# A change to a kernel

A Trainium2 kernel in raw Bass. Each change is traced through the code before it is run; then its result is given, and at the end why.

## The inputs

From the reference program:

~~~python
kernel_name = 'mk_gnn_preln_d4_gnn_r8_9b9afd'
~~~

The reference program's inputs, by name, type and shape:

~~~text
x: float32 [1250, 512]
src: int32 [20000]
dst: int32 [20000]
L0_gnn_W_l: float32 [512, 512]
L0_gnn_b_l: float32 [512]
L0_gnn_W_r: float32 [512, 512]
L0_gnn_gamma: float32 [512]
L0_gnn_beta: float32 [512]
L1_gnn_norm1_g: float32 [512]
L1_gnn_norm1_b: float32 [512]
L1_gnn_norm2_g: float32 [512]
L1_gnn_norm2_b: float32 [512]
L1_gnn_W_conv: float32 [512, 512]
L1_gnn_b_conv: float32 [512]
L1_gnn_Wq: float32 [512, 512]
L1_gnn_Wk: float32 [512, 512]
L1_gnn_Wv: float32 [512, 512]
L1_gnn_Wo: float32 [512, 512]
L1_gnn_proj: float32 [256, 64]
L2_gnn_Ws: float32 [8, 512, 64]
L2_gnn_Wb: float32 [8, 64]
L2_gnn_a_w: float32 [8, 128]
L2_gnn_a_b: float32 [8]
L3_gnn_W: float32 [512, 1536]
~~~

## The kernel

This version passes the check below. Parts that the changes do not touch are left out, as marked.

~~~python
from contextlib import ExitStack
import concourse.bass as bass
from concourse import mybir
ALU = mybir.AluOpType
ACT = mybir.ActivationFunctionType
AX = mybir.AxisListType.X
F32, BF16, F16 = mybir.dt.float32, mybir.dt.bfloat16, mybir.dt.float16
I32, I16 = mybir.dt.int32, mybir.dt.int16
RMAX = bass.bass_isa.ReduceOp.max
N, E, D = 1250, 20000, 512
TILES, ROWS = 10, 125
KD = D // 128
# ... lines 13 to 15 left out
H, DH = 8, 64
# ... lines 17 to 34 left out
QUAD = 4
# ... lines 36 to 51 left out
def gnn_program(nc, a, out, layers=4):
    ctx = ExitStack()
    with ctx:
# ... lines 55 to 62 left out
        cntT = sb("cntT", [128, TILES, N], I16)
# ... lines 64 to 71 left out
        c16 = sb("c16", [128, 2 * H])
# ... lines 73 to 145 left out
        G = 13750
# ... lines 147 to 167 left out
        cntT_16 = [[region(o, [N], F16) for o in base] for base in (
# ... lines 169 to 171 left out
        wv = region(G, [KD, D])
        qf = region(G + 2048, [H, PB * MPERF])
        attn = region(G + 6144, [PB, D])
        attnT = region(G + 7168, [KD, NPERF])
        sq = [region(o, [KD * NPERF]) for o in (G + 11264, G + 12348)]
        kf = region(G + 6144, [H, PB * MPERF])
        qkT = [region(o, [KD * NPERF]) for o in (G + 10240, G + 13372)]
        qfT = [region((G, G + 11264)[h // 4] + PB * NPERF * (h % 4), [PB * NPERF]) for h in range(H)]
        v_perf = region(G + 16800, [PB, H, VA])
        kv_perf = region(5120, [H, PB, VA])
        h_gat = region(G + 6250, [TILES, D])
        ln_hi = region(0, [TILES, N], BF16)
        ln_lo = cntT[:, :, :].bitcast(F16)
        ln_row = [region(o, [N]) for o in (11250, 5000)]
        none_row = [region(12500 + 625 * i, [N], BF16) for i in range(2)]
        v_gat = region(G + 5000, [TILES, H, VA])
        w_gat = region(G + 12700, [KD, H, DH])
        a_rows = region(G + 8750, [H, 2 * DH])
        wb_row = region(G + 16000, [H, DH])
        prod = region(G + 7500, [H, DH])
        ab_row = region(G + 18050, [H])
        tb_rows = region(G + 16800, [N])
        b_bc = [region(G + 1250 * i, [N]) for i in range(2)]
        t_bc = [region(G + 2500 + 1250 * i, [N]) for i in range(2)]
        junk = region(G + 16512, [N], BF16)
        ring = [region(6250 + 1250 * i, [N]) for i in range(RINGS)]
        o_rows = region(12500, [N])
        mask = cnt[:, :, :].bitcast(BF16)
        hT3 = region(5120, [KD, N])
        w_k, w_q, w_v = [region(10120 + 2048 * i, [KD, D]) for i in range(3)]
        k_hi, k_lo, q_hi, q_lo = [region(o, [KD, N], F16) for o in (0, 2500, 21504, 24004)]
        v_pair = region(16384, [TILES, H, 2, DH], F16)
        q_both, k_both, k_rest = [[region(10120 + 1875 * b + 625 * i, [N], F16) for b in range(2)] for i in range(3)]
        o_sum = [region(13870 + 250 * i, [2 * ROWS]) for i in range(2)]
        turned = [region(5120 + 2500 * i, [TILES, 4, ROWS], F16) for i in range(2)]
        row3 = [region(26504 + 1250 * i, [N]) for i in range(ROWS3)]
        log_last = region(AW - N, [N])
        def log_tile(t):
            if t == TILES - 1:
                return log_last
            return (cnt, cntT)[t // HEAD_HALF][:, :, :].rearrange("p t n -> p (t n)").bitcast(F32)[:, N * (t % HEAD_HALF):N * (t % HEAD_HALF) + N]
        psW = [ctx.enter_context(nc.psum_tensor(f"wide{i}", [128, 1536], F32)) for i in range(2)]
        small = ctx.enter_context(nc.psum_tensor("small", [128, 1024], F32))
        psS = [small[:, 0:512], small[:, 512:1024]]
        def shift_ps(h):
            return psW[1][0:3 * TILES, 1024:1024 + ROWS] if h == 0 else small[0:3 * TILES, 384:384 + ROWS]
        turned_a = psW[1][0:ROWS, 0:1024].rearrange("p (b c) -> p b c", b=2)[:, :, 0:4 * ROWS].rearrange("p b (c i) -> p b c i", i=ROWS)
        turned_b = psW[1][0:ROWS, 1024:1024 + 2 * ROWS].rearrange("p (c i) -> p c i", i=ROWS)
        def bank(i):
            if i in (2, 3):
                return psS[i - 2]
            w, b = {0: (1, 0), 1: (1, 1), 4: (0, 2), 5: (0, 0), 6: (0, 1), 7: (1, 2)}[i]
            return psW[w][:, 512 * b:512 * b + 512]
# ... lines 225 to 233 stand in the diff
                "p u (t d) -> p u t d", d=VA)
        names = """ident_set w_gat_in sel_set x_in edges_in vec_in w_in wv_in wo_in edges_f32 edges_turned
# ... lines 236 to 242 stand in the diff
            atT_out o_full  conv_full conv_out wx_full wx_out wa_made c_full
            c_out rows_full rows_out rows_kept cols_turned cols_out gat_w_in ln_made none_made hi_made lo_made2 bb0_in bb1_in
            tb0_in tb1_in max2_made shift_made shift_turned shift_row shift_kept shift_lo_in shift_hi_in masked2
            relu2_made z2_made exp2_made used2 acc2_full acc2_out turned2 ones_set acc_read proj3_full proj3_1 proj3_out v3_full v3_hi v3_out
            stack0_set stack1_set w_maxed w_spread fit_set log_set score3_full score3_read max3_made exp3_made turned3a turned3b
            hi3a hi3b lo3a lo3b pv3_full o3_out folded3 waits_taken var_ready root_out dve_done stored phase_done pool_done""".split()
        S = {n: sem(n) for n in names}
        block = ctx.enter_context(nc.Block())
        class Order:
            def __init__(self, eng, semaphore):
                self.eng, self.sem, self.base, self.n = eng, semaphore, 0, 0
            def __call__(self, ins):
                self.n += 1
                ins.then_inc(self.sem, 1)
                self.eng.wait_ge(self.sem, self.base + self.n)
        def phase_end(eng, n):
            eng.drain().then_inc(S["phase_done"], 1)
            eng.wait_ge(S["phase_done"], 5 * n)
        def after(eng, signal, count):
            if not isinstance(count, int) or count > 0:
                eng.wait_ge(S[signal], count)
        def split_cols(eng, done, dst, rest, src):
            part = [dst[:, i, :] if len(dst.shape) == 3 else dst[:, :, i, :] for i in range(3)]
            done(eng.tensor_copy(part[0], src))
            done(eng.tensor_tensor(rest, src, part[0], ALU.subtract))
            done(eng.tensor_copy(part[1], rest))
            return eng.tensor_tensor(part[2], rest, part[1], ALU.subtract)
        def shift_of(eng, done, h):
            s, w = (lift[0:ROWS, i, :] for i in range(2))
            eng.wait_ge(S["max2_made"], TILES * (h + 1))
            if h == 1:
                eng.wait_ge(S["shift_made"], 1)
            done(eng.tensor_tensor(s, tcol[0:ROWS, h, :], b_max[0:ROWS, h % 2, :], ALU.add))
            done(eng.tensor_scalar(s, s, 0.8, 0.0, ALU.mult, ALU.max))
            done(eng.tensor_scalar(w, b_max[0:ROWS, h % 2, :], -0.2, None, ALU.mult))
            done(eng.tensor_tensor(w, w, s, ALU.subtract))
            if h >= 1:
                eng.wait_ge(S["shift_turned"], h)
            split_cols(eng, done, parts[0:ROWS, :, :], split_rest[0:ROWS, :], w).then_inc(S["shift_made"], 1)
        def has_big_count(eng):
            return eng.value_load(bounds_i[0:1, 3 * TILES:3 * TILES + 1], min_val=0, max_val=1)
        @block.sync
        def _(sp):
            col = "(k p) -> p k"
            sp.dma_start(e_raw[0:GROUPS, 0, :], a["dst"].rearrange("(p e) -> p e", p=GROUPS)).then_inc(S["edges_in"], 16)
            sp.dma_start(e_raw[0:GROUPS, 1, :], a["src"].rearrange("(p e) -> p e", p=GROUPS)).then_inc(S["edges_in"], 16)
            rows = "(k p) n -> p k n"
            sp.dma_start(w_nat[0], a["L0_gnn_W_l"].rearrange(rows, p=128)).then_inc(S["w_in"], 16)
            sp.dma_start(w_nat[1], a["L0_gnn_W_r"].rearrange(rows, p=128)).then_inc(S["w_in"], 16)
            for t in range(0, TILES, 5):
                sp.dma_start(x_nm[0:ROWS, t:t + 5, :], a["x"].rearrange("(t p) f -> p t f", p=ROWS)[:, t:t + 5, :]).then_inc(S["x_in"], 16)
            with nc.allow_non_contiguous_dma(reason="feature vectors as columns, 4 bytes a partition"):
                for i, name in enumerate(["L0_gnn_b_l", "L0_gnn_gamma", "L0_gnn_beta", "L1_gnn_norm1_g",
# ... lines 296 to 313 left out
            sp.dma_start(ab_row, a["L2_gnn_a_b"].partition_broadcast(128)).then_inc(S["gat_w_in"], 16)
            phase_end(sp, 4)
            def sources_in(h):
                sp.dma_start(b_bc[h % 2], rows_kept[H + h, :].partition_broadcast(128)).then_inc(S[f"bb{h % 2}_in"], 16)
            def targets_in(h):
                sp.dma_start(t_bc[h % 2], rows_kept[h, :].partition_broadcast(128)).then_inc(S[f"tb{h % 2}_in"], 16)
            def shift_in(h, signal, lo, hi):
                parts3 = shift_kept[h, :].rearrange("(r i) -> r i", r=3)
                sp.dma_start(ln_hi[ROWS:128, lo:hi, :], parts3.unsqueeze(1).to_broadcast([3, hi - lo, N])).then_inc(S[signal], 16)
            sp.wait_ge(S["rows_out"], 1)
            sp.dma_start(rows_kept, tb_rows[0:2 * H, :]).then_inc(S["rows_kept"], 16)
            sp.wait_ge(S["rows_kept"], 16)
            for h in range(2):
                sources_in(h)
            for h in range(2):
                targets_in(h)
            for h in range(H):
                sp.wait_ge(S["shift_row"], h + 1)
                sp.dma_start(shift_kept[h, :].rearrange("(q c) -> q c", c=ROWS), w_row[:, :]).then_inc(S["shift_kept"], 16)
                sp.wait_ge(S["shift_kept"], 16 * (h + 1))
                if h >= 1:
                    sp.wait_ge(S["masked2"], TILES * (h - 1) + HEAD_HALF)
                shift_in(h, "shift_lo_in", 0, HEAD_HALF)
                if 1 <= h < H - 1:
                    sp.wait_ge(S["relu2_made"], TILES * h)
                    targets_in(h + 1)
                if h + 2 < H:
                    sp.wait_ge(S["max2_made"], TILES * (h + 1))
                    sources_in(h + 2)
                if h >= 1:
                    sp.wait_ge(S["masked2"], TILES * h)
                shift_in(h, "shift_hi_in", HEAD_HALF, TILES)
            phase_end(sp, 5)
            w3 = a["L3_gnn_W"].rearrange(rows, p=128)
            sp.dma_start(w_v, w3[:, :, 2 * D:3 * D]).then_inc(S["w_in"], 16)
            sp.dma_start(w_k, w3[:, :, D:2 * D]).then_inc(S["w_in"], 16)
            sp.dma_start(w_q, w3[:, :, 0:D]).then_inc(S["w_in"], 16)
            def stack(h):
                g, b, own = h // 2, h % 2, slice(DH * (h % 2), DH * (h % 2) + DH)
                for dst, src in ((q_both[b][0:DH, :], q_hi), (q_both[b][DH:128, :], q_lo), (k_both[b][0:DH, :], k_hi),
                                 (k_both[b][DH:128, :], k_hi), (k_rest[b][0:DH, :], k_lo)):
                    sp.dma_start(dst, src[own, g, :]).then_inc(S[f"stack{b}_set"], 16)
            sp.wait_ge(S["proj3_full"], 2 * KD)
            for h in range(H):
                if h < 2:
                    sp.wait_ge(S["proj3_out"], KD + 1)
                elif h % 2 == 0:
                    sp.wait_ge(S["proj3_out"], KD + 1 + h // 2)
                if h >= 2:
                    sp.wait_ge(S["score3_full"], TILES * (h - 1))
                stack(h)
            rows_out = out.rearrange("(t p) f -> p t f", p=ROWS)
            for n, part in ((18, slice(0, D - DH)), (20, slice(D - DH, D))):
                sp.wait_ge(S["acc_read"], H + n)
                sp.dma_start(rows_out[:, :, part], x_nm[0:ROWS, :, part]).then_inc(S["stored"], 16)
            phase_end(sp, 6)
            sp.wait_ge(S["stored"], 32)
# ... lines 371 to 376 stand in the diff
                               pattern=[[-1, 128]], channel_multiplier=1).then_inc(S["ident_set"], 1)
            pool.memset(bar_c[:, :], BARRED).then_inc(S["bars_set"], 1)
            pool.iota(tile_lo, pattern=[[ROWS, TILES]], base=0, **many)
            pool.iota(up_row, pattern=[[1, GROUPS]], base=1, **many)
            done(pool.iota(down_row, pattern=[[-1, GROUPS]], base=GROUPS, **many))
            done(pool.memset(zero_bf[:, :], 0.0))
            pool.iota(iota_h[:, :], pattern=[[1, N]], base=0, **many).then_inc(S["consts_set"], 1)
            pool.memset(keps_c[:, :], KEPS)
            done(pool.memset(half_c[:, :], 0.0))
            for r in range(2):
                pool.memset(half_c[DH * r:DH * r + DH, r:r + 1], 0.5)
            done(pool.memset(sel[:, :, :], 0.0))
            for r in range(3):
                done(pool.affine_select(out=sel[:, :, :], in_=sel[:, :, :], compare_op=ALU.not_equal, fill=1.0, base=-r * TILES,
                                        pattern=[[-1, TILES], [0, 128]], channel_multiplier=1))
            pool.wait_ge(S["ident_set"], 1)
            pool.tensor_copy(ident_bf[:, :], ident[:, :]).then_inc(S["sel_set"], 1)
            pool.memset(hint_c[:, :], HINT)
            done(pool.memset(fold[:, :], 0.0))
            for r in range(2):
                done(pool.affine_select(out=fold[:, :], in_=fold[:, :], compare_op=ALU.not_equal, fill=1.0, base=-r * DH,
                                        pattern=[[-1, DH]], channel_multiplier=1))
            pool.memset(barred_c[:, :], -BARRED)
            done(pool.memset(ident_neg[:, :], 0.0))
            pool.affine_select(out=ident_neg[:, :], in_=ident_neg[:, :], compare_op=ALU.not_equal, fill=-1.0, base=0,
                               pattern=[[-1, 128]], channel_multiplier=1)
            done(pool.affine_select(out=sel_w[:, :], in_=ident_bf[:, :], compare_op=ALU.is_ge, fill=1.0, base=ROWS - 1,
                                    pattern=[[0, 128]], channel_multiplier=-1))
            phase_end(pool, 1)
# ... lines 406 to 417 stand in the diff
            pool.wait_ge(S["cols_out"], 1)
            for h in range(1, H):
                shift_of(pool, done, h)
            phase_end(pool, 5)
            pool.wait_ge(S["w_maxed"], 1)
            pool.partition_all_reduce(w_all[:, :], w_most[:, :], 128, RMAX).then_inc(S["w_spread"], 1)
            phase_end(pool, 6)
        @block.scalar
        def _(act):
            def copy(dst, src, **k):
                return act.activation(dst, src, ACT.Copy, **k)
            for n in range(2 * KD):
                act.wait_ge(S["w_turned"], n + 1)
                w = (w_a, w_b)[n // KD]
                copy(w[:, n % KD, :], psW[n % 2][:, 512 * (n // 2 % 3):512 * (n // 2 % 3) + 512]).then_inc(S["w_turn_read"], 1)
            def turned_counts(t, r):
                lo, hi = ((0, 4), (4, 8), (8, 10))[r]
                n = 3 * t + r
                act.wait_ge(S["counts_turning"], n + 1)
                src = psS[n % 2][0:ROWS, 0:(hi - lo) * ROWS].rearrange("p (b c) -> p b c", b=hi - lo)
                copy(cntT[0:ROWS, lo:hi, t * ROWS:(t + 1) * ROWS], src).then_inc(S["counts_turn_read"], 1)
            for t in range(TILES):
                if t >= 2:
                    turned_counts(t - 2, 2)
                act.wait_ge(S["tile_counted"], t + 1)
                if t >= 3:
                    act.wait_ge(S["counts_turning"], 3 * (t - 2))
                copy(cnt_f[t % 3][0:ROWS, :], psW[t % 2][0:ROWS, 0:N], accum_out=deg_col[0:ROWS, t:t + 1]).then_inc(S["counts_f32"], 1)
                if t == 0:
                    act.wait_ge(S["bars_set"], 1)
                act.activation(mask[0:ROWS, t, :], psW[t % 2][0:ROWS, 0:N], ACT.Relu, bias=bar_c[0:ROWS, :], scale=-BARRED).then_inc(S["mask_made"], 1)
                for r in range(2 if t >= 1 else 0):
                    turned_counts(t - 1, r)
            for t in (TILES - 2, TILES - 1):
                for r in range(2 if t == TILES - 2 else 0, 3):
                    turned_counts(t, r)
            act.wait_ge(S["deg_turned"], 1)
            copy(row_sb[:, :], psS[1][0:3 * TILES, 0:ROWS]).then_inc(S["deg_row_out"], 1)
            roots = [0]
            def take_root(rows, cols):
                roots[0] += 1
                act.wait_ge(S["var_ready"], roots[0])
                act.activation(root[0:rows, 0:cols], var_eps[0:rows, 0:cols], ACT.Sqrt).then_inc(S["root_out"], 1)
            def scale_y():
                for lo, hi, blocks in ((0, 2, 2), (2, HEAD_HALF, KD), (HEAD_HALF, TILES, KD)):
                    nodes = slice(lo * ROWS, hi * ROWS)
                    for f in range(blocks):
                        act.activation(yT[:, f, nodes], yT[:, f, nodes], ACT.Identity, bias=shf[:, f:f + 1],
                                       scale=scl[:, f:f + 1]).then_inc(S["y_scaled"], 1)
            def upper_part(l, t):
                act.wait_ge(S["h_made"], TILES * l + t + 1)
                act.mul(h_pair[0][0:ROWS, t, :], h32[t % RING][0:ROWS, :], HS).then_inc(S["h1_made"], 1)
            def relu_norm(l, between=None):
                take_root(ROWS, TILES)
                act.wait_ge(S["ln_ready"], l + 1)
                for t in range(TILES):
                    if l < 2 and t >= RING:
                        act.wait_ge(S["h_turned"], TILES * l + t - RING + 1)
                        act.wait_ge(S["h_split"], TILES * l + t - RING + 1)
                        if l == 0:
                            act.wait_ge(S["x_plus_h"], t - RING + 1)
# ... lines 479 to 487 left out
            def widen(l, big):
                for k in range(KD):
                    for j in BY_ACT:
                        n = TILES * (l * KD + k) + j
                        after(act, "cT_used", n - QUAD + 1)
                        copy(cntT_16[l][n % QUAD][0:ROWS, :], cntT[0:ROWS, j, :]).then_inc(S["cT_wide"], 1)
                    with act.If(big > 0):
                        for j in range(TILES):
                            after(act, "lo_used", TILES * (l * KD + k) + j)
                            copy(cntT_16[l][QUAD][0:ROWS, :], cntT[0:ROWS, j, :]).then_inc(S["lo_wide"], 1)
            def log_counts(t):
                own, pair = ln_row[t % 2 if t < TILES - 1 else 0], none_row[t % 2]
                after(act, "lo_made2", t - 1 if t < TILES - 1 else t)
                act.activation(own[0:ROWS, :], cntT[0:ROWS, t, :], ACT.Ln, bias=hint_c[0:ROWS, :]).then_inc(S["ln_made"], 1)
                after(act, "hi_made", t - 1)
                act.activation(pair[0:ROWS, :], cntT[0:ROWS, t, :], ACT.Identity, bias=barred_c[0:ROWS, :],
                               scale=BARRED).then_inc(S["none_made"], 1)
            phase_end(act, 1)
            big = has_big_count(act)
            relu_norm(0)
            widen(0, big)
            act.wait_ge(S["vec_in"], 16 * 10)
            act.wait_ge(S["x_plus_h"], TILES)
# ... lines 511 to 517 left out
            if layers >= 2:
# ... lines 519 to 564 left out
                widen(1, big)
                act.wait_ge(S["agg_full"], 2 * KD)
                act.wait_ge(S["agg_read"], KD)
# ... lines 568 to 658 left out
        def _(dve):
            done = Order(dve, S["dve_done"])
            tt, ts, stt = dve.tensor_tensor, dve.tensor_scalar, dve.scalar_tensor_tensor
            def take_wait():
                dve.sem_inc(S["waits_taken"], 1)
# ... lines 664 to 683 left out
            done(ts(tile_hi, tile_lo, float(ROWS), None, ALU.add))
            done(tt(flag[0], largest, tile_lo.unsqueeze(2).to_broadcast(shape), ALU.is_ge))
            done(tt(flag[1], smallest, tile_hi.unsqueeze(2).to_broadcast(shape), ALU.is_lt))
            done(tt(flag[0], flag[0], flag[1], ALU.mult))
            done(tt(flag[1], flag[0], up, ALU.mult))
            done(dve.tensor_reduce(hi, flag[1], AX, ALU.max))
            done(tt(flag[1], flag[0], down, ALU.mult))
            done(dve.tensor_reduce(rest, flag[1], AX, ALU.max))
            done(ts(lo, rest, -1.0, float(GROUPS), ALU.mult, ALU.add))
            done(ts(hi, hi, 1.0, None, ALU.max))
            done(ts(rest, hi, -1.0, None, ALU.add))
            done(tt(lo, lo, rest, ALU.min))
            done(tt(n_groups, hi, lo, ALU.subtract))
            done(dve.tensor_copy(incl, n_groups))
            for t in range(1, TILES):
                done(tt(incl[:, t:t + 1], incl[:, t - 1:t], n_groups[:, t:t + 1], ALU.add))
            done(tt(excl, incl, n_groups, ALU.subtract))
            for i, r in enumerate((lo, excl, incl)):
                c = dve.tensor_copy(bounds_i[:, i * TILES:(i + 1) * TILES], r)
            c.then_inc(S["bounds_set"], 1)
            dve.wait_ge(S["bounds_set"], 1)
            for g in range(CHUNKS):
                dve.sem_inc(S[f"hot{g}_free"], 2)
            start = dve.value_load(bounds_i[0:1, TILES:TILES + 1], min_val=0, max_val=TILES * GROUPS - 1)
            for t in range(TILES):
                if t == 1:
                    dve.wait_ge(S["x_in"], 32)
                if t >= 1:
                    x_stats(t - 1)
                first = dve.value_load(bounds_i[0:1, t:t + 1], min_val=0, max_val=GROUPS - 1)
                end = dve.value_load(bounds_i[0:1, 2 * TILES + t:2 * TILES + t + 1], min_val=1, max_val=TILES * GROUPS)
                with dve.Fori(start, end) as n:
                    k = nc.s_assert_within(n - start + first, 0, GROUPS - 1,
                                           skip_runtime_bounds_check_because="first + (end - start) <= GROUPS by construction")
                    for g in range(CHUNKS):
                        dve.wait_ge(S[f"hot{g}_free"], n + 1)
                        ts(hot_src[0:ROWS, n % 2, g, :], iota_h[0:ROWS, :], e_col[0:ROWS, 1, k, g:g + 1], None, ALU.is_equal)
                        ts(hot_dst[0:ROWS, n % 2, g, 0:ROWS], iota_h[0:ROWS, t * ROWS:(t + 1) * ROWS],
                           e_col[0:ROWS, 0, k, g:g + 1], None, ALU.is_equal).then_inc(S[f"hot{g}_made"], 1)
                start = end
            roots = [0]
            def rsqrt(dst, var):
                rows, cols = dst.shape
                ts(var_eps[0:rows, 0:cols], var, EPS, None, ALU.add).then_inc(S["var_ready"], 1)
                roots[0] += 1
                dve.wait_ge(S["root_out"], roots[0])
                done(dve.reciprocal(dst, root[0:rows, 0:cols]))
            def ln_stats(l):
                for t in range(0 if l == 3 else TILES - 1, TILES):
                    s = x_stats(t)
                done(s)
                for t in range(TILES):
                    s = dve.bn_aggr(mv[0:ROWS, t, :], bn6[0:ROWS, t, :])
                done(s)
                rsqrt(rstd[0:ROWS, :], mv[0:ROWS, :, 1])
                stt(nbias[0:ROWS, :], mv[0:ROWS, :, 0], -1.0, rstd[0:ROWS, :], ALU.mult, ALU.mult).then_inc(S["ln_ready"], 1)
                for t in range(TILES):
                    dve.wait_ge(S["h_turned"], TILES * l + t + 1)
                    dve.tensor_copy((hT if l < 3 else hT3)[:, :, t * ROWS:(t + 1) * ROWS], psS[t % 2][:, 0:KD * ROWS].rearrange("p (k c) -> p k c", k=KD)).then_inc(S["hT_made"], 1)
                    if l < 2:
# ... lines 744 to 753 stand in the diff
                        tt(cntT_16[l][QUAD][0:ROWS, :], cntT[0:ROWS, j, :], cntT_16[l][QUAD][0:ROWS, :], ALU.subtract).then_inc(S["lo_made"], 1)
                dve.wait_ge(S["agg_full"], l * KD + k + 1)
            def bn_over_nodes(src, ready, gamma, beta, s_out, b_out):
                for f in range(KD):
                    ready(f)
                    for c, (lo, hi) in enumerate(((0, 512), (512, 1024), (1024, N))):
                        s = dve.bn_stats(bns[:, f, c, :], src[:, f, lo:hi])
                done(s)
                for f in range(KD):
                    s = dve.bn_aggr(bnv[:, f, :], bns[:, f, :, :].rearrange("p c s -> p (c s)"))
                done(s)
                rsqrt(s_out[:, :], bnv[:, :, 1])
                done(tt(s_out[:, :], s_out[:, :], gamma, ALU.mult))
                done(tt(b_out[:, :], bnv[:, :, 0], s_out[:, :], ALU.mult))
                return tt(b_out[:, :], beta, b_out[:, :], ALU.subtract)
            def log_parts(t):
                own, pair = ln_row[t % 2 if t < TILES - 1 else 0][0:ROWS, :], none_row[t % 2][0:ROWS, :]
                dve.wait_ge(S["ln_made"], t + 1)
                dve.wait_ge(S["none_made"], t + 1)
                after(dve, "lo_made2", t if t >= 8 else 0)
                tt(ln_hi[0:ROWS, t, :], own, pair, ALU.min).then_inc(S["hi_made"], 1)
                dve.wait_ge(S["hi_made"], t + 1)
                stt(ln_lo[0:ROWS, t, :], ln_hi[0:ROWS, t, :], FLOOR, own, ALU.max, ALU.subtract).then_inc(S["lo_made2"], 1)
            def add_back(base, relu):
                dve.wait_ge(S["y_stats"], base // TILES + 1)
                for f in range(2, KD):
                    ts(yT[:, f, 0:2 * ROWS], yT[:, f, 0:2 * ROWS], scl[:, f:f + 1], shf[:, f:f + 1], ALU.mult, ALU.add).then_inc(S["y_started"], 1)
                if relu:
                    dve.wait_ge(S["x_plus_h"], TILES)
                for t in range(TILES):
                    dve.wait_ge(S["z_turned"], base + t + 1)
                    x, z = x_nm[0:ROWS, t, :], psS[t % 2][0:ROWS, :]
                    (stt(x, z, 0.0, x, ALU.max, ALU.add) if relu else tt(x, x, z, ALU.add)).then_inc(S["x_updated"], 1)
                    if t >= 1:
                        dve.wait_ge(S["x_updated"], base + t)
                        x_stats(t - 1)
                dve.wait_ge(S["x_updated"], base + TILES)
            def sums(h, signal, steps):
                dve.wait_ge(S[signal], steps)
                acc = acc_view(small)
                rd = rden[0:ROWS, :]
                rd2 = rd.rearrange("p (u t) -> p u t", u=2)
                done(ts(rd2, acc[:, :, :, DH], TINY, None, ALU.max))
                done(dve.reciprocal(rd, rd))
                done(tt(head_sum[0:ROWS, :, :, :], acc[:, :, :, 0:DH], rd2.unsqueeze(3).to_broadcast([ROWS, 2, HEAD_HALF, DH]), ALU.mult))
                xs = x_nm[0:ROWS, :, :].rearrange("p t (h d) -> p t h d", h=H)[:, :, h, :]
                tt(xs, xs, head_sum[0:ROWS, :, :, :].rearrange("p u t d -> p (u t) d"), ALU.add).then_inc(S["acc_read"], 1)
            dve.wait_ge(S["counts_f32"], TILES)
            split_cols(dve, done, parts[0:ROWS, :, :], split_rest[0:ROWS, :], deg_col[0:ROWS, :]).then_inc(S["deg_split"], 1)
            dve.wait_ge(S["deg_wide"], 1)
            done(blocks_out(dve.tensor_copy, pos_b, psW[0], 128))
            done(dve.tensor_reduce(bnd[:, 0, 0:1], pos_b[0:1, :], AX, ALU.max))
            done(ts(bnd[:, 0, 0:1], bnd[:, 0, 0:1], EXACT16, None, ALU.is_gt))
            done(dve.tensor_copy(bounds_i[:, 3 * TILES:3 * TILES + 1], bnd[:, 0, 0:1]))
            phase_end(dve, 1)
            big = has_big_count(dve)
# ... lines 810 to 814 left out
            for k in range(KD):
                counts_of_block(0, k, big)
                tt(aggT[:, k, :], psW[k % 2][:, 0:N], rdeg_b, ALU.mult).then_inc(S["agg_taken"], 1)
# ... lines 818 to 821 left out
            if layers >= 2:
# ... lines 823 to 837 left out
                def key_features(h):
                    dve.wait_ge(S["kf_exp"], h + 1)
                    ts(kf[:, h, :], kf[:, h, :], MPERF ** -0.5, KEPS, ALU.mult, ALU.add).then_inc(S["kf_made"], 1)
# ... lines 841 to 844 left out
                def key_values(g):
                    dve.wait_ge(S["kv_full"], g + 1)
                    dve.tensor_copy(kv_perf[:, 2 * g:2 * g + 2, :, :], pair_view(bank((7, 6, 0, 1)[g]))).then_inc(S["kv_out"], 1)
                def attended(g):
                    dve.wait_ge(S["at_full"], g + 1)
                    at = pair_view(bank(2 + g % 2))
                    inv = pz[:, 2 * g:2 * g + 2, :]
                    done(ts(inv, at[:, :, :, DH], KEPS, None, ALU.add))
                    done(dve.reciprocal(inv, inv))
                    for b in range(PB):
                        m = tt(attn[:, b, 2 * DH * g:2 * DH * g + 2 * DH].rearrange("p (h d) -> p h d", h=2), at[:, :, b, 0:DH],
                               inv[:, :, b].unsqueeze(2).to_broadcast([128, 2, DH]), ALU.mult)
                    m.then_inc(S["at_out"], 1)
                half_norms(1)
                dve.wait_ge(S["diag_out"], 1)
                key_most(range(0, 4))
                key_bias(0)
                for h in range(4):
                    key_features(h)
                def value_rows(b):
                    dve.wait_ge(S["v_full"], b + 1)
                    dve.tensor_copy(v_perf[:, b, :, 0:DH], bank((5, 3)[b]).rearrange("p (h d) -> p h d", h=H)).then_inc(S["v_out"], 1)
                value_rows(0)
                half_norms(0)
                dve.wait_ge(S["diag_out"], 2)
                key_most((4, 6, 5, 7))
                query_bias(0)
                key_bias(1)
                for h in range(4, 8):
                    key_features(h)
                    if h < 6:
                        query_bias(h - 3)
                value_rows(1)
                query_bias(3)
                query_bias(4)
                query_bias(5)
                key_values(0)
                key_values(1)
                query_bias(6)
                query_bias(7)
                key_values(2)
                key_values(3)
                for g in range(4):
                    attended(g)
                bn_over_nodes(hT, lambda f: dve.wait_ge(S["hT_made"], TILES * 2), g1_c, b1_c, scl1, shf1)
                phase_end(dve, 3)
                def score_weights(r):
                    own, half = slice(H * r, H * r + H), a_rows[:, :, DH * r:DH * r + DH]
                    for k in range(KD):
                        done(tt(prod, w_gat[:, k, :, :], half, ALU.mult))
                        done(dve.tensor_reduce(wa[:, k, own], prod, AX, ALU.add))
                    done(tt(prod, wb_row, half, ALU.mult))
                    return dve.tensor_reduce(c16[:, own], prod, AX, ALU.add)
                for f in range(KD):
# ... lines 899 to 917 stand in the diff
                    dve.wait_ge(S["conv_out"], f + 1)
                    done(tt(yT[:, f, :], yT[:, f, :], hT[:, f, :], ALU.add))
                bn_over_nodes(yT, add_conv, g2_c, b2_c, scl, shf).then_inc(S["y_stats"], 1)
                add_back(TILES, False)
            else:
                phase_end(dve, 3)
            phase_end(dve, 4)
            if layers >= 3:
                ln_stats(2)
                def values(t):
                    dve.wait_ge(S["wx_full"], t + 1)
                    tt(v_gat[0:ROWS, t, :, 0:DH], psS[t % 2][0:ROWS, :].rearrange("p (h d) -> p h d", h=H), wb_row[0:ROWS, :, :],
                       ALU.add).then_inc(S["wx_out"], 1)
                def largest_source(q):
                    h, i = divmod(q, TILES)
                    if i == 0:
                        dve.wait_ge(S[f"bb{h % 2}_in"], 16 * (h // 2 + 1))
                        after(dve, "shift_made", h - 1)
                    after(dve, "max2_made", q)
                    take_wait()
                    dve.tensor_tensor_reduce(junk[0:ROWS, :], b_bc[h % 2][0:ROWS, :], mask[0:ROWS, i, :], 1.0, 2 * NEG, ALU.subtract, ALU.max,
                                             b_max[0:ROWS, h % 2, i:i + 1]).then_inc(S["max2_made"], 1)
                dve.wait_ge(S["gat_w_in"], 48)
                for t in range(2 * KD - 1, TILES):
                    log_parts(t)
                values(0)
                dve.wait_ge(S["cols_turned"], 1)
                cols = psW[1][0:ROWS, 0:TILES * 2 * H].rearrange("p (t q) -> p q t", t=TILES)
                dve.tensor_copy(tcol[0:ROWS, :, :], cols[:, 0:H, :])
                ts(b08[0:ROWS, :, :], cols[:, H:2 * H, :], 0.8, None, ALU.mult)
                ts(b02[0:ROWS, :, :], cols[:, H:2 * H, :], 0.2, None, ALU.mult).then_inc(S["cols_out"], 1)
                values(1)
                for q in range(LEAD):
                    largest_source(q)
                    if q == TILES - 1:
                        dve.wait_ge(S["cols_out"], 1)
                        shift_of(dve, done, 0)
                    if q % 2 == 1:
                        values(2 + q // 2)
                for n in range(H * TILES):
                    row = ring[n % RINGS][0:ROWS, :]
                    dve.wait_ge(S["masked2"], n + 1)
                    dve.wait_ge(S["relu2_made"], n + 1)
                    tt(row, psW[0][0:ROWS, 0:N], row, ALU.add).then_inc(S["z2_made"], 1)
                    if n + LEAD < H * TILES:
                        largest_source(n + LEAD)
                    if n % TILES == 4 and n >= TILES:
                        sums(n // TILES - 1, "turned2", n // TILES)
                    if n >= H * TILES - TILES:
                        t = n - (H - 1) * TILES
                        if t == 0:
                            dve.wait_ge(S["max2_made"], H * TILES)
                        if t > HEAD_HALF:
                            dve.wait_ge(S["log_set"], t)
                        tt(log_tile(t)[0:ROWS, :], ln_hi[0:ROWS, t, :], ln_lo[0:ROWS, t, :], ALU.subtract).then_inc(S["log_set"], 1)
# ... lines 973 to 975 left out
            if layers >= 4:
# ... lines 977 to 986 left out
                done(tt(unit[:, 3:4], fit[:, 1:2], fit[:, 2:3], ALU.mult))
# ... lines 988 to 1012 left out
                def add_quad(q):
                    dve.wait_ge(S["folded3"], 2 * q + 2)
                    rd = den3[0:ROWS, QUAD * q:QUAD * q + QUAD]
                    done(ts(rd, rd, 0.5, unit[0:ROWS, 3:4], ALU.max, ALU.mult))
                    done(dve.reciprocal(rd, rd))
                    for i in range(QUAD):
                        h, t = divmod(QUAD * q + i, TILES)
                        own = x_nm[0:ROWS, t, DH * h:DH * h + DH]
                        at = 512 + DH * (QUAD * (q % 2) + i)
                        m = stt(own, small[0:ROWS, at:at + DH], den3[0:ROWS, QUAD * q + i:QUAD * q + i + 1], own, ALU.mult, ALU.add)
                    m.then_inc(S["acc_read"], 1)
                dve.wait_ge(S["log_set"], 2 * TILES)
                for n in range(H * TILES + 2):
                    if n < H * TILES:
# ... lines 1027 to 1030 left out
                        dve.tensor_tensor_reduce(row3[n % ROWS3][0:ROWS, :], psW[0][0:ROWS, 0:N], log_tile(t)[0:ROWS, :], 1.0, LOWEST,
                                                 ALU.add, ALU.max, mcol[0:ROWS, t:t + 1]).then_inc(S["score3_read"], 1)
                        dve.wait_ge(S["score3_read"], n + 1)
                        ts(neg_max[0:ROWS, t:t + 1], mcol[0:ROWS, t:t + 1], unit[0:ROWS, 2:3], CAP, ALU.mult, ALU.min).then_inc(S["max3_made"], 1)
                    if n >= 9 and (n - 9) % QUAD == 0 and (n - 9) // QUAD < H * TILES // QUAD - 1:
                        add_quad((n - 9) // QUAD)
                    if 2 <= n < H * TILES + 2:
                        lower(n - 2)
                add_quad(H * TILES // QUAD - 1)
            phase_end(dve, 6)
        @block.tensor
        def _(pe):
# ... lines 1043 to 1058 left out
            for n in range(2 * KD):
# ... lines 1060 to 1065 left out
                m.then_inc(S["w_turned"], 1)
# ... lines 1067 to 1107 left out
            def spread(ps, row, signal):
                for t in range(TILES):
                    m = pe.matmul(block_at(ps, 128, t), sel[:, t, :], row, start=True, stop=True)
                m.then_inc(signal, 1)
# ... lines 1112 to 1126 left out
            def aggregate(l, big):
# ... lines 1128 to 1132 left out
                pe.wait_ge(S["h_split"], TILES * (l + 1))
                for k in range(KD):
                    if k >= 2:
                        pe.wait_ge(S["agg_taken"], l * KD + k - 1)
                    for j in range(TILES):
                        signal, count = widened(l, k, j)
                        pe.wait_ge(S[signal], count)
                        tile(k, j, cntT_16[l][(TILES * (l * KD + k) + j) % QUAD], j == 0).then_inc(S["cT_used"], 1)
                    with pe.If(big > 0):
                        for j in range(TILES):
                            pe.wait_ge(S["lo_made"], TILES * (l * KD + k) + j + 1)
                            tile(k, j, cntT_16[l][QUAD], False).then_inc(S["lo_used"], 1)
                    close(psW[k % 2]).then_inc(S["agg_full"], 1)
# ... lines 1146 to 1156 left out
            big = has_big_count(pe)
            turn_h(0)
            aggregate(0, big)
            for f in range(KD):
                pe.wait_ge(*((S["y_out"], f - 1) if f >= 2 else (S["agg_taken"], KD - 1 + f)))
                for k in range(2 * KD):
                    w, r = ((w_b, hT), (w_a, aggT))[k // KD]
                    if f == 0 and k == KD:
                        pe.wait_ge(S["agg_taken"], KD)
# ... lines 1166 to 1169 left out
            if layers >= 2:
# ... lines 1171 to 1306 left out
                aggregate(1, big)
                pe.wait_ge(S["w_in"], 16 * 5)
                for f in range(KD):
                    if f >= 2:
                        pe.wait_ge(S["conv_out"], f - 1)
                    if f < 2:
                        pe.wait_ge(S["agg_taken"], 2 * KD - 1 + f)
                    for k in range(KD):
                        if f == 0:
                            pe.wait_ge(S["agg_read"], k + 1)
# ... lines 1317 to 1322 left out
            if layers >= 3:
                turn_h(2)
                pe.wait_ge(S["wa_made"], 1)
                pe.matmul(psW[1][0:2 * H, 512:513], c16[0:1, :], ident[0:1, 0:1], start=True, stop=True).then_inc(S["c_full"], 1)
# ... lines 1327 to 1397 left out
            if layers >= 4:
# ... lines 1399 to 1414 left out
                def score(n):
# ... lines 1416 to 1419 left out
                    own = slice(t * ROWS, (t + 1) * ROWS)
                    b = h % 2
                    wide_matmul(pe, psW[0], ROWS, q_both[b][:, own], k_both[b], True, False)
                    wide_matmul(pe, psW[0], ROWS, q_both[b][0:DH, own], k_rest[b][0:DH, :], False, True).then_inc(S["score3_full"], 1)
# ... lines 1424 to 1446 left out
                def fold_pair(pair):
# ... lines 1448 to 1450 left out
                    for s in range(2):
                        at = 512 + DH * (QUAD * (q % 2) + 2 * (pair % 2) + s)
# ... lines 1453 to 1488 left out
~~~

## The check

Each version is built for the chip and then run in the instruction-level simulator with its race detector on. The run must end, and the outputs must be finite and agree with the reference within bounds. A version can fail by a data race, a semaphore race, a deadlock, NaN or inf, wrong values, a read of memory that it has not written, or a refusal by the build. The simulator fills memory that was never written with NaN and refuses most reads of bytes that still belong to an earlier tile.

## Change 1, to the kernel above

~~~diff
--- before.py
+++ after.py
@@ -225,9 +225,9 @@
         def pair_view(ps):
             return ps[:, 0:2 * PB * VA].rearrange("p (h b d) -> p h b d", h=2, b=PB)
         BY_ACT = (0, 1, 2, 3, 4, 6, 7, 8)
-        BY_DVE = (5, 9)
+        BY_POOL = (5, 9)
         def widened(l, k, j):
-            own, signal = (BY_DVE, "cV_wide") if j in BY_DVE else (BY_ACT, "cT_wide")
+            own, signal = (BY_POOL, "cP_wide") if j in BY_POOL else (BY_ACT, "cT_wide")
             return signal, len(own) * (l * KD + k) + own.index(j) + 1
         def acc_view(ps):
             return ps[0:ROWS, 0:1024].rearrange("p (u c) -> p u c", u=2)[:, :, 0:HEAD_HALF * VA].rearrange(
@@ -236,7 +236,7 @@
             edge_cols group_bounds bounds_turned bounds_set consts_set hot0_made hot1_made hot2_made hot3_made
             hot0_free hot1_free hot2_free hot3_free tile_counted counts_f32 mask_made bars_set counts_turning
             counts_turn_read deg_split deg_turned deg_row_out deg_wide ln_ready h_made h_turned hT_made
-            x_plus_h h1_made h_split cT_wide cT_used cV_wide lo_wide lo_made lo_used agg_full agg_taken agg_read w_turned
+            x_plus_h h1_made h_split cT_wide cT_used cP_wide lo_wide lo_made lo_used agg_full agg_taken agg_read w_turned
             w_turn_read y_full y_out y_stats y_scaled y_started z_turned x_updated  qk_full qk_out v_full v_out
             proj_turned proj_out sq_made diag_full diag_out uk_full uk_max kmax_all kbias_set kf_exp
             kf_made uq_full uq_max qf_exp  qf_turned qfT_out kv_full kv_out at_full at_out at_turned
@@ -371,6 +371,12 @@
         @block.gpsimd
         def _(pool):
             done = Order(pool, S["pool_done"])
+            def widen(l):
+                for k in range(KD):
+                    for j in BY_POOL:
+                        n = TILES * (l * KD + k) + j
+                        pool.wait_ge(S["cT_used"], n - QUAD + 1)
+                        pool.tensor_copy(cntT_16[l][n % QUAD][0:ROWS, :], cntT[0:ROWS, j, :]).then_inc(S["cP_wide"], 1)
             many = dict(allow_small_or_imprecise_dtypes=True, channel_multiplier=0)
             done(pool.memset(ident[:, :], 1.0))
             pool.affine_select(out=ident[:, :], in_=ident[:, :], compare_op=ALU.is_equal, fill=0.0, base=0,
@@ -406,12 +412,14 @@
             for t in range(TILES):
                 pool.wait_ge(S["h_made"], t + 1)
                 pool.tensor_tensor(x_nm[0:ROWS, t, :], x_nm[0:ROWS, t, :], h32[t % RING][0:ROWS, :], ALU.add).then_inc(S["x_plus_h"], 1)
+            widen(0)
             phase_end(pool, 2)
             for i in range(2):
                 half = slice(H // 2 * i, H // 2 * i + H // 2)
                 pool.wait_ge(S["uk_max"], H // 2 * (i + 1))
                 pool.partition_all_reduce(kmaxa[:, half], kmax[:, half], 128, RMAX).then_inc(S["kmax_all"], 1)
             phase_end(pool, 3)
+            widen(1)
             phase_end(pool, 4)
             pool.wait_ge(S["hT_made"], 3 * TILES)
             pool.memset(v_gat[0:ROWS, :, :, DH], 1.0).then_inc(S["ones_set"], 1)
@@ -744,10 +752,6 @@
                         dve.wait_ge(S["h1_made"], TILES * l + t + 1)
                         stt(h_pair[1][0:ROWS, t, :], h32[t % RING][0:ROWS, :], HS, h_pair[0][0:ROWS, t, :], ALU.mult, ALU.subtract).then_inc(S["h_split"], 1)
             def counts_of_block(l, k, big):
-                for j in BY_DVE:
-                    n = TILES * (l * KD + k) + j
-                    dve.wait_ge(S["cT_used"], n - QUAD + 1)
-                    dve.tensor_copy(cntT_16[l][n % QUAD][0:ROWS, :], cntT[0:ROWS, j, :]).then_inc(S["cV_wide"], 1)
                 with dve.If(big > 0):
                     for j in range(TILES):
                         dve.wait_ge(S["lo_wide"], TILES * (l * KD + k) + j + 1)
@@ -899,19 +903,17 @@
                     tt(hT[:, f, 0:NPERF], hT[:, f, 0:NPERF], oT[:, f, :], ALU.add)
                     done(ts(hT[:, f, NPERF:N], hT[:, f, NPERF:N], oT[:, f, NPERF - 1:NPERF], None, ALU.add))
                 for k in range(KD):
-                    counts_of_block(1, k, big)
                     if k == 1:
                         dve.wait_ge(S["w_gat_in"], 16 * KD)
                         dve.wait_ge(S["gat_w_in"], 48)
+                        done(score_weights(0))
+                        done(tt(c16[:, 0:H], c16[:, 0:H], ab_row, ALU.add))
+                    if k == 2:
+                        score_weights(1).then_inc(S["wa_made"], 1)
+                    counts_of_block(1, k, big)
                     stt(aggT[:, k, :], psW[k % 2][:, 0:N], scl1[:, k:k + 1], rdeg_b, ALU.mult, ALU.mult).then_inc(S["agg_taken"], 1)
                     dve.wait_ge(S["agg_taken"], KD + k + 1)
                     stt(aggT[:, k, :], pos_b, shf1[:, k:k + 1], aggT[:, k, :], ALU.mult, ALU.add).then_inc(S["agg_read"], 1)
-                    if k in (1, 2):
-                        done(score_weights(k - 1))
-                    if k == 1:
-                        done(tt(c16[:, 0:H], c16[:, 0:H], ab_row, ALU.add))
-                    if k == 2:
-                        dve.sem_inc(S["wa_made"], 1)
                 def add_conv(f):
                     for t in range(max(2 * f - 1, 0), 2 * f + 1):
                         log_parts(t)
~~~

### Trace

1. The hunks in order.
 - Hunk 1: `BY_DVE` becomes `BY_POOL = (5, 9)`, and `widened` returns "cP_wide" for those tiles.
 - Hunk 2: semaphore `cV_wide` is renamed `cP_wide`.
 - Hunk 3: a Pool `widen(l)` copies `cntT[0:ROWS, j, :]` (I16) into `cntT_16[l][n % QUAD]` (F16), waiting on `cT_used`.
 - Hunk 4: `widen(0)` goes after the `x_plus_h` loop and before `phase_end(pool, 2)`; `widen(1)` goes between `phase_end(pool, 3)` and `phase_end(pool, 4)`.
 - Hunk 5: the DVE loop over `BY_DVE` leaves `counts_of_block`.
 - Hunk 6: the `score_weights` work moves ahead of `counts_of_block(1, k, big)` for k = 1 and 2, and `wa_made` is incremented by the last reduce instead of a `sem_inc`. It touches `prod`, `wa`, `c16`.

2. Counts of `cP_wide`. `widened` gives `2 * (l*KD + k) + own.index(j) + 1`. For l=0, k=0 the PE waits for 1 at j=5 and 2 at j=9. For l=0, k=2 it waits for 5 and 6; for l=1, k=3 it waits for 15 and 16. Pool increments once per copy in that order, 2*4 per layer, total 16. Pool is the only incrementer in the printed lines, and the increment sits on the copy itself. For reads of SBUF by another engine, the Trainium skill's GPSIMD page says a writing instruction completes when the data of all eight cores has landed. The counts agree.

3. Could Pool overwrite a slot still being read? Pool waits `cT_used >= n - QUAD + 1`. At n=5 that is 2, slot 1; the previous owner n=1 is the second use, so it has been read. At n=9 it waits for 6, slot 1, previous owner n=5. At n=25 it waits for 22, slot 1, owner n=21. At n=39 it waits for 36, slot 3, owner n=35. In layer 1, n=45 waits for 42: 40 uses came from layer 0, so tiles 40 and 41 have been used, and 41 owned slot 1. At n=79 it waits for 76, owner 75. Since `cT_used` rises only on PE matmuls issued in tile order, every overwrite follows its reader.

4. Could Pool touch the layer 1 buffers before their earlier contents are dead? The base offsets are in lines left out. However, n=45 in slot 1 needs 42 uses, and use 41 required the ACT copy into that same slot; n=55 and n=59 in slot 3 follow ACT's n=43. So each slot Pool writes was first taken over by ACT under ACT's own ordering. The question is settled without the offsets.

5. Does anyone change `cntT` while Pool reads it? ACT writes it in `turned_counts`, before `phase_end(act, 1)`; Pool's `widen(0)` follows `phase_end(pool, 1)`, whose wait is 5 on `phase_done`. The other writer is DVE's `log_parts`, because `ln_lo = cntT[:, :, :].bitcast(F16)`. Formerly the DVE's own copies preceded it on one queue; now the copies are Pool's. The chain: the last Pool copy, n=79, raises `cP_wide` to 16; the PE waits for it before its tile; `close(...)` increments `agg_full`; the DVE waits `agg_full >= 8` in `counts_of_block(1, 3, big)`; only later does `add_conv` call `log_parts(0)`. That chain covers tiles 5 and 9. ACT's `log_counts` only reads `cntT`, and it also has `agg_full >= 2 * KD` printed after its `widen(1)`. Closed.

6. Could the new placement deadlock? In phase 2 Pool first runs ten `x_plus_h` adds, each needing only `h_made`. ACT's `relu_norm(0)` may wait on those adds, and they do not depend on `widen`. Then the PE enters `aggregate(0)`; tiles 0 to 4 come from ACT, and tile 5 needs Pool, which needs two uses. ACT's n=6 needs 3 uses, n=8 needs 5. The order 0,1 used, then 5 copied, is acyclic. ACT, PE and Pool all do this between `phase_end` 1 and 2: the printed lines show no phase end between relu_norm and widen, or turn_h and aggregate. For layer 1, the old DVE copies came after `phase_end(dve, 3)`, and the PE needed them, so `aggregate(1)` must be in phase 4, where Pool's `widen(1)` now is. No cycle.

7. Waits removed with the DVE block: the `cT_used` waits. What else on the DVE leaned on them? The If branch uses slot `QUAD`, guarded by `lo_wide`; the reads of `psW[k % 2]` are guarded by `agg_full >= l*KD + k + 1`, still printed. The `aggT` writes sit after that wait. Nothing loses its order.

8. Operand legality: both operands are SBUF, 125 partitions starting at 0, unit step, I16 to F16. Tensor copy is listed among GPSIMD's operations, and PSUM is not involved. Pool already casts with `pool.tensor_copy(ident_bf[:, :], ident[:, :])`. Counts up to 2048 are exact in F16; larger ones are the branch's business. Sharing the port with the DVE costs time only.

9. The moved `score_weights`. `prod` spans G+7500 to G+8012, clear of `a_rows` (G+8750), `w_gat` (G+12700 to G+14748), `wb_row` and `ab_row`. Both input waits still precede `score_weights(0)`. Could `prod` now land while something older is live? The new start is after `agg_read` for k=0, when previously it was after k=1's evacuation. ACT and Pool were filling `cntT_16[1]` during both intervals, so those slots were already concurrent with `prod`. The `oT` reads that precede the loop are on the same queue, with later `done` waits. The DMAs' own triggers are in lines left out; they cannot have needed `agg_taken` of k=1, since the old wait also preceded it.

10. Order in c16 and wa. For r=0 every writer has `done`, and the `ab_row` add follows a `done`. For r=1 every multiply and `wa` reduce has `done`, and the final reduce into `c16[:, 8:16]` carries `wa_made`. The PE's `wait_ge(S["wa_made"], 1)` therefore sees all of it complete. `Order` counts only its own semaphore, so that extra increment does not disturb it. Next, `agg_taken`: PE's block 2 needs 5, raised at k=0; block 3 needs 6, raised at k=1 before the second `score_weights`. The delay creates no mutual wait. With big counts the PE waits for `lo_made` behind `score_weights`, which depends only on the input DMAs.

11. Weighing: the riskiest new access is Pool's read of `cntT` against the DVE's later writes through `ln_lo`, closed by `cP_wide`, the PE's use and `dve.wait_ge(S["agg_full"], l * KD + k + 1)`. The unseen DMA triggers leave a small remainder. The forecast is a pass.

Verdict before the run: it passes the check (chance of passing: 88 in 100).

### Result

The version passed the check. It also gave the right result on a Trainium2 chip.

## Why change 1 passed

A near version deadlocked:

~~~text
DeadlockException: Deadlock detected!
simulate(): machine quiescent with 50 timeline(s) still parked — deadlock:
  core 0 I-1017: parked on SemWait { wait: SyncWait { sync_type: semaphore, id: 142, ant_name: Some("cT_used"), wait_mode: sem_ge_imm, wait_value: Some(47), wait_reg: None }, receive_overhead_ns: 8 }
  core 0 I-10444: parked on SemWait { wait: SyncWait { sync_type: semaphore, id: 143, ant_name: Some("cP_wide"), wait_mode: sem_ge_imm, wait_value: Some(9), wait_reg: None }, receive_overhead_ns: 29 }
[cut]
~~~

From that version to this one:

~~~diff
--- before.py
+++ after.py
@@ -420,6 +420,6 @@
                 pool.partition_all_reduce(kmaxa[:, half], kmax[:, half], 128, RMAX).then_inc(S["kmax_all"], 1)
             phase_end(pool, 3)
+            widen(1)
             phase_end(pool, 4)
-            widen(1)
             pool.wait_ge(S["hT_made"], 3 * TILES)
             pool.memset(v_gat[0:ROWS, :, :, DH], 1.0).then_inc(S["ones_set"], 1)
~~~

The change could most easily have broken at the placement of `widen(1)`. It must stand before `phase_end(pool, 4)`, because the PE needs Pool's tiles to finish layer 1, and the DVE's `counts_of_block(1, k, big)` loop, which waits on the PE's `agg_full`, stands before `phase_end(dve, 4)`. `phase_end` waits for `5 * n`, here 20 arrivals.

The near version puts `widen(1)` after that barrier. Its message fits exactly. `cP_wide` 9 is `2 * (1*4 + 0) + 0 + 1`, the PE's wait for layer 1, k=0, j=5. `cT_used` 47 is `n - QUAD + 1` for n=50, the scalar engine's copy for k=1, j=0. The PE has used tiles 40 to 44, so `cT_used` stands at 45. The third link, Pool parked inside `phase_end(pool, 4)`, is likely: the cut message does not show it, but the moved line leaves no other place.

In the passing version Pool reaches n=45 after barrier 3 and waits only for `cT_used` 42, which tiles 40 and 41 supply. The deciding rule comes from the code: work that others need before arriving at a barrier must precede the worker's own arrival. The chip run confirmed the right result.

The trace in hindsight. Step 6 decided it: the PE needs the copies in phase 4, "where Pool's `widen(1)` now is". That the PE's aggregation lies there was inferred from the old DVE placement; the near version's parked wait on `cP_wide` 9 agrees.

Step 5 is false in "The other writer is DVE's `log_parts`". The DVE also writes `cntT` later through `log_tile(t)`, whose view picks from `(cnt, cntT)[t // HEAD_HALF]`. That write comes after `phase_end(dve, 4)`, a barrier at which Pool arrives, with a drain, only after its last `widen(1)` copy, and the `agg_full` chain also precedes it.

Step 9 is false in "ACT and Pool were filling `cntT_16[1]` during both intervals": before the change the DVE, not Pool, copied tiles 5 and 9. Its conclusion stands, because ACT's tiles already used all four slots. Step 9 also rests on left-out lines for the DMA triggers; the pass settles that doubt for the simulator, and the chip gave the right result. The other counts hold on recount.

To carry over. When per-phase work moves to another engine, check that it stands before that engine's arrival at any barrier which its consumers, directly or through further engines, can reach only after using the work.
